# A change to a kernel

A Trainium2 kernel in Tile for eight cores. Each change is traced through the code before it is run; then its result is given, and at the end why.

## The inputs

From the reference program:

~~~python
kernel_name = 'mk_xattn_ffn_d1_seqx_r2_aa3513'
~~~

The reference program's inputs, by name, type and shape, before any split over the cores:

~~~text
x: bfloat16 [8, 512, 512]
ctx_1024: bfloat16 [8, 77, 512]
L0_xattn_Wq: bfloat16 [512, 512]
L0_xattn_bq: bfloat16 [512]
L0_xattn_Wk: bfloat16 [512, 512]
L0_xattn_bk: bfloat16 [512]
L0_xattn_Wv: bfloat16 [512, 512]
L0_xattn_bv: bfloat16 [512]
L0_xattn_Wo: bfloat16 [512, 512]
L0_xattn_bo: bfloat16 [512]
L0_ffn_ln1_weight: bfloat16 [512]
L0_ffn_ln1_bias: bfloat16 [512]
L0_ffn_ln2_weight: bfloat16 [512]
L0_ffn_ln2_bias: bfloat16 [512]
L0_ffn_qkv_weight: bfloat16 [768, 512]
L0_ffn_proj_weight: bfloat16 [512, 512]
L0_ffn_router_weight: bfloat16 [512, 8]
L0_ffn_moe_w1: bfloat16 [8, 512, 1024]
L0_ffn_moe_w2: bfloat16 [8, 1024, 512]
~~~

## The kernel

This version passes the check below. Parts that the changes do not touch are left out, as marked.

~~~python
import concourse.bass as bass
from concourse import mybir
from concourse.masks import make_identity
AF = mybir.ActivationFunctionType
OP = mybir.AluOpType
F32 = mybir.dt.float32
BF = mybir.dt.bfloat16
I32 = mybir.dt.int32
U32 = mybir.dt.uint32
ET = mybir.EngineType
AX = mybir.AxisListType
GROUP = [list(range(8))]
EPS = 1e-5
CAP = 1280.0
NEG = -1.0e30
SCALE = 1.0 / (32.0 ** 0.5)
HALF = 256
def input_shard_spec():
    return {}
def kernel(tc, ins, outs):
    nc = tc.nc
    out = outs[0]
    V, S, G, PE = nc.vector, nc.scalar, nc.gpsimd, nc.tensor
    x_rows = ins["x"].rearrange("s (q r) d -> (s q) r d", r=32)
    ctx_rows = ins["ctx_1024"].rearrange("s k d -> (s k) d")
# ... lines 26 to 39 stand in the diff
        V.memset(ones[:], 1.0)
        tri = cp.tile([128, 128], BF, name="tri")
        V.memset(tri[:], 1.0)
        G.affine_select(tri[:], tri[:], pattern=[[1, 128]], compare_op=OP.is_gt, fill=0.0, base=0, channel_multiplier=-1)
        iota256 = cp.tile([128, HALF], BF, name="iota256")
        G.iota(iota256[:], pattern=[[1, HALF]], base=0, channel_multiplier=0, allow_small_or_imprecise_dtypes=True)
        iotaf = cp.tile([128, HALF], F32, name="iotaf")
        G.iota(iotaf[:], pattern=[[1, HALF]], base=0, channel_multiplier=0, allow_small_or_imprecise_dtypes=True)
        iota8 = cp.tile([128, 8], F32, name="iota8")
        G.iota(iota8[:], pattern=[[1, 8]], base=0, channel_multiplier=0, allow_small_or_imprecise_dtypes=True)
        pi = cp.tile([128, 1], I32, name="pi")
        G.iota(pi[:], pattern=[[0, 1]], base=0, channel_multiplier=1)
        pil = cp.tile([128, 1], I32, name="pil")
        V.tensor_scalar(pil[:], pi[:], 15, None, op0=OP.bitwise_and)
        psi = cp.tile([128, 1], I32, name="psi")
        V.tensor_scalar(psi[:], pi[:], 4, None, op0=OP.arith_shift_right)
        pf = cp.tile([128, 3], F32, name="pf")
        V.tensor_copy(pf[:, 0:1], pil[:])
        V.tensor_copy(pf[:, 1:2], psi[:])
        V.tensor_copy(pf[:, 2:3], pi[:])
        cs = cp.tile([128, 8, 16], F32, name="cs")
        G.iota(cs[:], pattern=[[1, 8], [0, 16]], base=0, channel_multiplier=0, allow_small_or_imprecise_dtypes=True)
        cil = cp.tile([128, 8, 16], F32, name="cil")
        G.iota(cil[:], pattern=[[0, 8], [1, 16]], base=0, channel_multiplier=0, allow_small_or_imprecise_dtypes=True)
        V.tensor_scalar(cs[:], cs[:], pf[:, 1:2], None, op0=OP.is_ge)
        V.tensor_scalar(cil[:], cil[:], pf[:, 0:1], None, op0=OP.is_equal)
        V.tensor_tensor(cs[:], cs[:], cil[:], op=OP.mult)
        maskB = cp.tile([128, 128], BF, name="maskB")
        V.tensor_scalar(maskB[:], cs[:].rearrange("p a b -> p (a b)"), 1.0, -NEG, op0=OP.subtract, op1=OP.mult)
# ... lines 69 to 131 stand in the diff
            bq, bk = vecs[:, 0:4], vecs[:, 4:8]
            l1w, l1b, l2w, l2b = vecs[:, 8:12], vecs[:, 12:16], vecs[:, 16:20], vecs[:, 20:24]
            KW = 4 * 77
            kvm = a1.tile([128, KW + 528], BF, name="kvm")
            G.memset(kvm[:, KW:], 0.0)
            vm = kvm[:, KW:].rearrange("p (h d) -> p h d", h=16)
            G.memset(vm[0:77, :, 32:33], 1.0)
            ctxT = a1.tile([128, 4, 77], BF, name="ctxT")
            b = bank(BF, 1024)
            for k in range(4):
                PE.transpose(b[:, k * 128 : k * 128 + 77], ctx[:, k * 128 : k * 128 + 128], ident[0:77, 0:77])
            V.tensor_copy(ctxT[:], b[:, 0:512].rearrange("p (k c) -> p k c", k=4)[:, :, 0:77])
# ... lines 144 to 157 stand in the diff
            kva = a1.tile([128, 8, KW + 528], BF, name="kva")
# ... lines 159 to 194 stand in the diff
                for q in range(2):
                    a3 = av[q][:, 0:264].rearrange("p (h d) -> p h d", h=8)
                    rr = rall[:, grp, 8 * q : 8 * q + 8]
                    V.reciprocal(rr, a3[:, :, 32])
                    V.tensor_tensor(
# ... lines 200 to 209 stand in the diff
                            c = (u * 4 + m) * 64
                            PE.matmul(
# ... lines 212 to 225 stand in the diff
                        PE.matmul(
                            av[h // 8][64 * u : 64 * u + 64, (h % 8) * 33 : (h % 8) * 33 + 33],
                            pts[h % 4][:, c : c + 64],
# ... lines 229 to 286 stand in the diff
                        qkT[32 * g : 32 * g + 32, 0:4, t * 128 : t * 128 + 128], start=False, stop=True,
                    )
# ... lines 289 to 328 stand in the diff
        for t in range(4):
            V.max(m8[:, t, :], lg[:, t, :])
            V.max_index(ix[:, t, :], m8[:, t, :], lg[:, t, :])
        ixf = kp.tile([128, 4, 2], F32, name="ixf")
        V.tensor_copy(ixf[:], ix[:, :, 0:2])
        oh = [kp.tile([128, 4, 8], F32, name=f"oh{i}") for i in range(2)]
        for i in range(2):
            V.tensor_tensor(oh[i][:], iota8[:].unsqueeze(1).to_broadcast([128, 4, 8]), ixf[:, :, i : i + 1].to_broadcast([128, 4, 8]), op=OP.is_equal)
        M = kp.tile([128, 4, 8], F32, name="M")
        V.tensor_tensor(M[:], oh[0][:], oh[1][:], op=OP.add)
        Ms = kp.tile([128, 3, 8], BF, name="Ms")
        V.tensor_tensor(Ms[:, 0:2, :], M[:, bass.ds(0, 2, step=2), :], M[:, bass.ds(1, 2, step=2), :], op=OP.add)
        V.tensor_tensor(Ms[:, 2, :], Ms[:, 0, :], Ms[:, 1, :], op=OP.add)
        b = bank()
        PE.matmul(b[:, 0:16], tri[:], Ms[:, 0:2, :].rearrange("p a e -> p (a e)"), start=True, stop=True)
        PE.matmul(b[:, 16:32], ones[:], Ms[:, 0:2, :].rearrange("p a e -> p (a e)"), start=True, stop=True)
        cf = kp.tile([1, 3, 16], F32, name="cf")
        ci = kp.tile([1, 16, 3], I32, name="ci")
        V.tensor_scalar(cf[:, 0, :], b[0:1, 16:32], 1.0, None, op0=OP.max)
        V.tensor_scalar(cf[:, 1, :], b[0:1, 16:32], 128.0, 127.0, op0=OP.is_gt, op1=OP.mult)
        V.tensor_scalar(cf[:, 2, :], b[0:1, 16:32], 128.0, 511.0, op0=OP.is_gt, op1=OP.mult)
        V.tensor_scalar(cf[:, 1:3, :], cf[:, 1:3, :], 1.0, None, op0=OP.add)
        V.tensor_copy(ci[:], cf[:].rearrange("p a b -> p b a"))
        R = kp.tile([128, 4, 8], F32, name="R")
        R4 = R[:].rearrange("p (a u) e -> p a u e", u=2)
        M4 = M[:].rearrange("p (a u) e -> p a u e", u=2)
        rk = b[:, 0:16].rearrange("p (a e) -> p a e", a=2)
        V.tensor_scalar(R4[:, :, 0, :], rk, 1.0, None, op0=OP.add)
        V.tensor_tensor(R4[:, :, 1, :], R4[:, :, 0, :], M4[:, :, 0, :], op=OP.add)
        V.tensor_tensor(R[:], R[:], M[:], op=OP.mult)
        V.tensor_scalar(R[:], R[:], -1.0, None, op0=OP.add)
        allc = kp.tile([128, 8, 8], BF, name="allc")
        with tc.collective(replica_groups=GROUP, shared_outs=[allc[:]], sems=1) as cc:
            (recv,) = cc.sems
            inc = cc.remote_dma_broadcast_einops(allc[:], Ms[:, 2, :], remote_sem=recv, repeat="R p e -> S p R e")
            cc.wait_inc(recv, inc, acquire=[allc[:]])
# ... lines 365 to 367 left out
        S.activation(ee[:], dd[:], AF.Exp)
        p1 = kp.tile([128, 4, 1], F32, name="p1")
        V.tensor_scalar(p1[:], ee[:], 1.0, None, op0=OP.add)
        V.reciprocal(p1[:], p1[:])
        p2 = kp.tile([128, 4, 1], F32, name="p2")
        V.tensor_tensor(p2[:], p1[:], ee[:], op=OP.mult)
        pe_ = kp.tile([128, 4, 8], F32, name="pe_")
        V.tensor_tensor(oh[0][:], oh[0][:], p1[:].to_broadcast([128, 4, 8]), op=OP.mult)
        V.tensor_tensor(oh[1][:], oh[1][:], p2[:].to_broadcast([128, 4, 8]), op=OP.mult)
        V.tensor_tensor(pe_[:], oh[0][:], oh[1][:], op=OP.add)
        pre = kp.tile([128, 4, 8], F32, name="pre")
        V.memset(pre[:, 0, :], 0.0)
        for t in range(3):
            V.tensor_tensor(pre[:, t + 1, :], pre[:, t, :], M[:, t, :], op=OP.add)
        tot = kp.tile([128, 8], F32, name="tot")
        V.tensor_reduce(tot[:], allc[:].rearrange("p r e -> p e r"), axis=AX.X, op=OP.add)
        totb = kp.tile([128, 8], BF, name="totb")
        V.tensor_copy(totb[:], tot[:])
        lessc = kp.tile([128, 8, 8], F32, name="lessc")
        V.tensor_tensor(lessc[:], allc[:], less[:].unsqueeze(2).to_broadcast([128, 8, 8]), op=OP.mult)
        lsum = kp.tile([128, 8], F32, name="lsum")
        V.tensor_reduce(lsum[:], lessc[:].rearrange("p r e -> p e r"), axis=AX.X, op=OP.add)
        b = bank()
        PE.matmul(b[:, 0:8], tri[:], totb[:], start=True, stop=True)
        V.tensor_tensor(lsum[:], lsum[:], b[:, 0:8], op=OP.add)
        ok = kp.tile([128, 4, 8], F32, name="ok")
        V.tensor_tensor(ok[:], pre[:], lsum[:].unsqueeze(1).to_broadcast([128, 4, 8]), op=OP.add)
        V.tensor_scalar(ok[:], ok[:], CAP, None, op0=OP.is_lt)
        TW = kp.tile([128, 4, 8, 3], BF, name="TW")
        V.tensor_tensor(TW[:, :, :, 2], pe_[:], ok[:], op=OP.mult)
# ... lines 398 to 514 stand in the diff
~~~

## The check

Each version is built for the chip and then run in the instruction-level simulator with its race detector on. The run must end, and the outputs must be finite and agree with the reference within bounds. A version can fail by a data race, a semaphore race, a deadlock, NaN or inf, wrong values, a read of memory that it has not written, or a refusal by the build. The simulator fills memory that was never written with NaN and refuses most reads of bytes that still belong to an earlier tile. Tile gives a tile its slot at its first write; tiles of one tag take their slots in the order in which the code first writes them, while other ready work may be reordered; a deadlock over slots is found when the kernel is built.

## Change 1, to the kernel above

~~~diff
--- before.py
+++ after.py
@@ -26,14 +26,16 @@
     pid = nc.partition_id()
     with (
         tc.sbuf_pool(name="const", bufs=1) as cp,
-        tc.sbuf_pool(name="wts", bufs=4) as wp,
+        tc.sbuf_pool(name="wts", bufs=6) as wp,
         tc.sbuf_pool(name="keep", bufs=1) as kp,
         tc.psum_pool(name="ps", bufs=1) as pp,
     ):
         nbank = [0]
-        def bank(dtype=F32, n=512):
-            nbank[0] += 1
-            return pp.tile([128, n], dtype, name=f"b{nbank[0] % 8}")
+        def bank(dtype=F32, n=512, i=None):
+            if i is None:
+                nbank[0] = (nbank[0] + 1) % 8
+                i = nbank[0]
+            return pp.tile([128, n], dtype, name=f"b{i}")
         ident = cp.tile([128, 128], BF, name="ident")
         make_identity(nc, ident[:])
         ones = cp.tile([128, 128], BF, name="ones")
@@ -69,63 +71,50 @@
         mall = cp.tile([77, 8, 3, 4], BF, name="mall")
         V.memset(mall[:], 0.0)
         G.affine_select(mall[:], mall[:], pattern=[[4, 8], [32, 3], [1, 4]], compare_op=OP.is_ge, fill=NEG, base=0, channel_multiplier=-1)
-        maskX = cp.tile([77, 12], BF, name="maskX")
+        maskX = cp.tile([77, 64], BF, name="maskX")
+        V.memset(maskX[:], 0.0)
         pid_p = G.partition_id()
-        G.tensor_copy(maskX[:], mall[:, bass.ds(pid_p, 1), :, :].rearrange("p a b c -> p (a b c)"))
+        G.tensor_copy(maskX[:, 0:12], mall[:, bass.ds(pid_p, 1), :, :].rearrange("p a b c -> p (a b c)"))
         fall = cp.tile([128, 8, 8], F32, name="fall")
         V.memset(fall[:], 1.0)
         G.affine_select(fall[:], fall[:], pattern=[[1, 8], [-1, 8]], compare_op=OP.is_gt, fill=0.0, base=0, channel_multiplier=0)
         less = cp.tile([128, 8], F32, name="less")
         G.tensor_copy(less[:], fall[:, bass.ds(pid_p, 1), :].rearrange("p a b -> p (a b)"))
-        mhalf = cp.tile([128, 1], F32, name="mhalf")
+        mhalf = cp.tile([128, 4], F32, name="mhalf")
         V.memset(mhalf[:], -0.5)
         rows = kp.tile([24, 128], BF, name="rows")
         xt = kp.tile([128, 4, 512], BF, name="xt")
-        nc.sync.dma_start(xt[:], x_rows[:, bass.ds(pid * 4, 4), :])
-        for i, n in enumerate(["L0_xattn_bq", "L0_xattn_bk", "L0_ffn_ln1_weight", "L0_ffn_ln1_bias", "L0_ffn_ln2_weight", "L0_ffn_ln2_bias"]):
-            nc.scalar.dma_start(rows[4 * i : 4 * i + 4, :], ins[n].rearrange("(m p) -> m p", p=128))
         resid = kp.tile([128, 4, 512], F32, name="resid")
         z = kp.tile([128, 4, 512], BF, name="z")
         vecs = kp.tile([128, 24], F32, name="vecs")
         rw = kp.tile([128, 4, 8], BF, name="rw")
+        lg = kp.tile([128, 4, 8], F32, name="lg")
         with tc.sbuf_pool(name="A", bufs=1) as ap_:
-          a1_cm = tc.sbuf_pool(name="A1", bufs=1)
-          a1 = a1_cm.__enter__()
-          if True:
+            a1_cm = tc.sbuf_pool(name="A1", bufs=1)
+            a1 = a1_cm.__enter__()
             ctx = a1.tile([77, 512], BF, name="ctx")
-            nc.sync.dma_start(ctx[:], ins["ctx_1024"][bass.ds(pid, 1), :, :].rearrange("a k d -> (a k) d"))
-            wx = {}
-            for n in ["Wk", "Wv", "Wq", "Wo"]:
-                wx[n] = (ap_ if n == "Wo" else a1).tile([128, 4, 512], BF, name=n)
-                nc.sync.dma_start(wx[n][:], ins["L0_xattn_" + n].rearrange("(k p) d -> p k d", p=128))
+            wk = a1.tile([128, 4, 512], BF, name="wA")
+            wv = ap_.tile([128, 4, 512], BF, name="wB")
+            wq = a1.tile([128, 4, 512], BF, name="wq")
             bvb = ap_.tile([128, 512], BF, name="bvb")
+            bob = ap_.tile([128, 512], BF, name="bob")
+            qkvr = a1.tile([128, 6, 512], BF, name="qkvr")
+            def wview(n):
+                return ins[n].rearrange("(k p) d -> p k d", p=128)
+            qv = ins["L0_ffn_qkv_weight"].rearrange("(g c d) h -> g d c h", g=4, c=6, d=32)
+            for i, n in enumerate(["L0_xattn_bq", "L0_xattn_bk", "L0_ffn_ln1_weight", "L0_ffn_ln1_bias", "L0_ffn_ln2_weight", "L0_ffn_ln2_bias"]):
+                nc.scalar.dma_start(rows[4 * i : 4 * i + 4, :], ins[n].rearrange("(m p) -> m p", p=128))
             nc.scalar.dma_start(bvb[:], ins["L0_xattn_bv"][:].partition_broadcast(128))
-            bob = ap_.tile([128, 512], BF, name="bob")
             nc.scalar.dma_start(bob[:], ins["L0_xattn_bo"][:].partition_broadcast(128))
-            nc.scalar.dma_start(rw[:], ins["L0_ffn_router_weight"].rearrange("(k p) e -> p k e", p=128))
-            qkvr = a1.tile([128, 6, 512], BF, name="qkvr")
-            qv = ins["L0_ffn_qkv_weight"].rearrange("(g c d) h -> g d c h", g=4, c=6, d=32)
-            for g in range(4):
-                nc.sync.dma_start(qkvr[32 * g : 32 * g + 32, :, :], qv[g])
-            prr = a1.tile([128, 4, 512], BF, name="prr")
-            nc.sync.dma_start(prr[:], ins["L0_ffn_proj_weight"].rearrange("(k p) d -> p k d", p=128))
-            w1s, w2s = [], []
-            for e in range(8):
-                a = wp.tile([128, 4, 1024], BF, name="w1")
-                nc.sync.dma_start(a[:], ins["L0_ffn_moe_w1"][e].rearrange("(k p) f -> p k f", p=128))
-                b = wp.tile([128, 8, 512], BF, name="w2")
-                nc.sync.dma_start(b[:], ins["L0_ffn_moe_w2"][e].rearrange("(k p) f -> p k f", p=128))
-                w1s.append(a)
-                w2s.append(b)
-            def bnorm(src, tag):
-                st = ap_.tile([128, 6], F32, name="st" + tag)
-                V.bn_stats(st[:], src)
-                mv = ap_.tile([128, 2], F32, name="mv" + tag)
-                V.bn_aggr(mv[:], st[:])
-                r = ap_.tile([128, 1], F32, name="rs" + tag)
-                V.tensor_scalar(r[:], mv[:, 1:2], EPS, None, op0=OP.add)
-                G.tensor_tensor(r[:], r[:], mhalf[:], op=OP.pow)
-                return mv, r
+            nc.scalar.dma_start(rw[:], wview("L0_ffn_router_weight"))
+            with tc.manual_schedule(engines={ET.SP}):
+                nc.sync.dma_start(ctx[:], ins["ctx_1024"][bass.ds(pid, 1), :, :].rearrange("a k d -> (a k) d"))
+                nc.sync.dma_start(wk[:], wview("L0_xattn_Wk"))
+                nc.sync.dma_start(wv[:], wview("L0_xattn_Wv"))
+                nc.sync.dma_start(xt[:], x_rows[:, bass.ds(pid * 4, 4), :])
+                nc.sync.dma_start(wq[:], wview("L0_xattn_Wq"))
+                for g in range(4):
+                    nc.sync.dma_start(qkvr[32 * g : 32 * g + 32, :, :], qv[g])
             b = bank(BF, 1024)
             PE.transpose(b[:, 0:24], rows[:], ident[0:24, 0:24])
             V.tensor_copy(vecs[:], b[:, 0:24])
@@ -144,14 +133,14 @@
             b = bank()
             for m in range(4):
                 for k in range(4):
-                    PE.matmul(b[:, m * 77 : m * 77 + 77], wx["Wk"][:, k, m * 128 : m * 128 + 128], ctxT[:, k, :], start=(k == 0), stop=(k == 3))
+                    PE.matmul(b[:, m * 77 : m * 77 + 77], wk[:, k, m * 128 : m * 128 + 128], ctxT[:, k, :], start=(k == 0), stop=(k == 3))
             V.tensor_tensor(
                 kvm[:, 0:KW].rearrange("p (m c) -> p m c", m=4), b[:, 0:KW].rearrange("p (m c) -> p m c", m=4),
                 bk.unsqueeze(2).to_broadcast([128, 4, 77]), op=OP.add,
             )
             b = bank()
             for k in range(4):
-                PE.matmul(b[0:77, :], ctxT[:, k, :], wx["Wv"][:, k, :], start=(k == 0), stop=(k == 3))
+                PE.matmul(b[0:77, :], ctxT[:, k, :], wv[:, k, :], start=(k == 0), stop=(k == 3))
             V.tensor_tensor(
                 vm[0:77, :, 0:32], b[0:77, :].rearrange("p (h d) -> p h d", h=16), bvb[0:77, :].rearrange("p (h d) -> p h d", h=16), op=OP.add,
             )
@@ -159,36 +148,59 @@
             with tc.collective(replica_groups=GROUP, shared_outs=[kva[:]], sems=1) as cc:
                 inc = cc.remote_dma_broadcast_einops(kva[:], kvm[:], remote_sem=cc.sems[0], repeat="R p f -> S p R f")
                 cc.wait_inc(cc.sems[0], inc, acquire=[kva[:]])
+            wo = ap_.tile([128, 4, 512], BF, name="wB")
+            prr = a1.tile([128, 4, 512], BF, name="wA")
+            V.tensor_copy(wo[0:1, 0, 0:1], kvm[0:1, KW : KW + 1])
+            w1s, w2s = [], []
+            with tc.manual_schedule(engines={ET.SP}):
+                nc.sync.dma_start(wo[:], wview("L0_xattn_Wo"))
+                nc.sync.dma_start(prr[:], wview("L0_ffn_proj_weight"))
+                for e in range(8):
+                    a = wp.tile([128, 4, 1024], BF, name="w1")
+                    nc.sync.dma_start(a[:], ins["L0_ffn_moe_w1"][e].rearrange("(k p) f -> p k f", p=128))
+                    b = wp.tile([128, 8, 512], BF, name="w2")
+                    nc.sync.dma_start(b[:], ins["L0_ffn_moe_w2"][e].rearrange("(k p) f -> p k f", p=128))
+                    w1s.append(a)
+                    w2s.append(b)
+            def stats(src, mv):
+                st = ap_.tile([128, 6], F32, name=f"st{nbank[0] % 2}")
+                V.bn_stats(st[:], src)
+                V.bn_aggr(mv, st[:])
             xnT = a1.tile([128, 4, 128, 4], BF, name="xnT")
-            for t in range(4):
-                mv, r = bnorm(xt[:, t, :], f"a{t}")
-                xn = a1.tile([128, 512], BF, name=f"xn{t}")
-                V.tensor_scalar(xn[:], xt[:, t, :], mv[:, 0:1], r[:], op0=OP.subtract, op1=OP.mult)
+            mva = ap_.tile([128, 4, 2], F32, name="mva")
+            ra = ap_.tile([128, 4], F32, name="ra")
+            for t in range(4):
+                st = ap_.tile([128, 6], F32, name=f"sta{t}")
+                V.bn_stats(st[:], xt[:, t, :])
+                V.bn_aggr(mva[:, t, :], st[:])
+                if t % 2 == 1:
+                    V.tensor_scalar(ra[:, t - 1 : t + 1], mva[:, t - 1 : t + 1, 1], EPS, None, op0=OP.add)
+                    G.tensor_tensor(ra[:, t - 1 : t + 1], ra[:, t - 1 : t + 1], mhalf[:, 0:2], op=OP.pow)
+            for t in range(4):
+                xn = a1.tile([128, 512], BF, name=f"xn{t % 2}")
+                V.tensor_scalar(xn[:], xt[:, t, :], mva[:, t, 0:1], ra[:, t : t + 1], op0=OP.subtract, op1=OP.mult)
                 b = bank(BF, 1024)
                 for k in range(4):
                     PE.transpose(b[:, k * 128 : k * 128 + 128], xn[:, k * 128 : k * 128 + 128], ident[:])
-                S.copy(xnT[:, :, :, t], b[:, 0:512].rearrange("p (k c) -> p k c", k=4))
-            x1 = ap_.tile([128, 4, 512], F32, name="x1")
-            for t in range(4):
-                G.tensor_tensor(x1[:, t, :], xt[:, t, :], bob[:], op=OP.add)
+                (V.tensor_copy if t % 2 else S.copy)(xnT[:, :, :, t], b[:, 0:512].rearrange("p (k c) -> p k c", k=4))
             QT = a1.tile([128, 4, 512], BF, name="QT")
             for m in range(4):
                 b = bank()
                 for k in range(4):
-                    PE.matmul(b[:], wx["Wq"][:, k, m * 128 : m * 128 + 128], xnT[:, k, :, :].rearrange("p c t -> p (c t)"), start=(k == 0), stop=(k == 3))
-                S.activation(QT[:, m, :], b[:], AF.Identity, bias=bq[:, m : m + 1])
+                    PE.matmul(b[:], wq[:, k, m * 128 : m * 128 + 128], xnT[:, k, :, :].rearrange("p c t -> p (c t)"), start=(k == 0), stop=(k == 3))
+                if m % 2:
+                    V.tensor_scalar(QT[:, m, :], b[:], bq[:, m : m + 1], None, op0=OP.add)
+                else:
+                    S.activation(QT[:, m, :], b[:], AF.Identity, bias=bq[:, m : m + 1])
+            x1 = ap_.tile([128, 4, 512], F32, name="x1")
+            for t in range(4):
+                G.tensor_tensor(x1[:, t, :], xt[:, t, :], bob[:], op=OP.add)
             WT = ap_.tile([128, 4, 6, 128], BF, name="WT")
             for k in range(4):
                 b = bank(BF, 1024)
                 for c in range(6):
                     PE.transpose(b[:, c * 128 : c * 128 + 128], qkvr[:, c, k * 128 : k * 128 + 128], ident[:])
-                S.copy(WT[:, k, :, :].rearrange("p c d -> p (c d)"), b[:, 0:768])
-            PT = ap_.tile([128, 4, 512], BF, name="PT")
-            for m in range(4):
-                b = bank(BF, 1024)
-                for o in range(4):
-                    PE.transpose(b[:, o * 128 : o * 128 + 128], prr[:, o, m * 128 : m * 128 + 128], ident[:])
-                S.copy(PT[:, m, :], b[:, 0:512])
+                V.tensor_copy(WT[:, k, :, :].rearrange("p c d -> p (c d)"), b[:, 0:768])
             aoT = ap_.tile([128, 4, 512], BF, name="aoT")
             rall = ap_.tile([128, 8, 16], F32, name="rall")
             def normalise(av, grp, ao):
@@ -200,10 +212,11 @@
                         ao[:, 256 * q : 256 * q + 256].rearrange("p (h d) -> p h d", h=8), a3[:, :, 0:32],
                         rr.unsqueeze(2).to_broadcast([128, 8, 32]), op=OP.mult,
                     )
-            for sp in range(4):
+            def xscores(sp):
                 pts = []
                 for j in range(4):
-                    b = bank()
+                    b = bank(i=j)
+                    PE.matmul(b[0:77, :], ident[0:77, 0:77], maskX[:].unsqueeze(1).to_broadcast([77, 8, 64]), start=True, stop=False)
                     for u in range(2):
                         s = 2 * sp + u
                         for m in range(4):
@@ -212,14 +225,14 @@
                                 b[0:77, c : c + 64],
                                 kva[32 * j : 32 * j + 32, s, m * 77 : m * 77 + 77],
                                 QT[32 * j : 32 * j + 32, m, s * 64 : s * 64 + 64],
-                                start=True, stop=True,
+                                start=False, stop=(u == 1 and m == 3),
                             )
-                    bm = b[0:77, :].rearrange("p (u i) -> p u i", u=8)[:, :, 0:12]
-                    V.tensor_tensor(bm, bm, maskX[:].unsqueeze(1).to_broadcast([77, 8, 12]), op=OP.add)
-                    pt = a1.tile([77, 512], BF, name=f"pt{j}")
+                    pt = a1.tile([77, 512], BF, name=f"pt{sp % 2}{j}")
                     S.activation(pt[:], b[0:77, :], AF.Exp, scale=SCALE)
                     pts.append(pt)
-                av = [bank(), bank()]
+                return pts
+            def xvalues(sp, pts):
+                av = [bank(i=4), bank(i=5)]
                 for h in range(16):
                     for u in range(2):
                         c = (u * 4 + h // 4) * 64
@@ -229,58 +242,84 @@
                             kva[0:77, 2 * sp + u, KW + h * 33 : KW + h * 33 + 33],
                             start=True, stop=True, tile_position=(0, 64 * u),
                         )
-                ao = a1.tile([128, 512], BF, name=f"ao{sp}")
+                ao = a1.tile([128, 512], BF, name=f"ao{sp % 2}")
                 normalise(av, sp, ao)
-                b = bank(BF, 1024)
+                return ao
+            def xtrans(sp, ao):
+                b = bank(BF, 1024, i=6)
                 for m in range(4):
                     PE.transpose(b[:, m * 128 : m * 128 + 128], ao[:, m * 128 : m * 128 + 128], ident[:])
                 V.tensor_copy(aoT[:, :, sp * 128 : sp * 128 + 128], b[:, 0:512].rearrange("p (m c) -> p m c", m=4))
+            PT = ap_.tile([128, 4, 512], BF, name="PT")
+            pend = xscores(0)
+            for sp in range(4):
+                nxt = xscores(sp + 1) if sp < 3 else None
+                ao = xvalues(sp, pend)
+                b = bank(BF, 1024, i=7)
+                for o in range(4):
+                    PE.transpose(b[:, o * 128 : o * 128 + 128], prr[:, o, sp * 128 : sp * 128 + 128], ident[:])
+                V.tensor_copy(PT[:, sp, :], b[:, 0:512])
+                xtrans(sp, ao)
+                pend = nxt
             a1_cm.__exit__(None, None, None)
             a2_cm = tc.sbuf_pool(name="A2", bufs=1, reuse_waits="tile")
             a2 = a2_cm.__enter__()
             hid = ap_.tile([128, 4, 512], F32, name="hid")
             lnT = a2.tile([128, 4, 512], BF, name="lnT")
-            for t in range(4):
-                b = bank()
-                for k in range(4):
-                    PE.matmul(b[:], aoT[:, k, bass.ds(t, 128, step=4)], wx["Wo"][:, k, :], start=(k == 0), stop=(k == 3))
-                V.tensor_tensor(x1[:, t, :], b[:], x1[:, t, :], op=OP.add)
-                mv, r = bnorm(x1[:, t, :], f"b{t}")
-                V.tensor_scalar(hid[:, t, :], x1[:, t, :], mv[:, 0:1], r[:], op0=OP.subtract, op1=OP.mult)
-                r2 = ap_.tile([128, 1], F32, name=f"r2{t}")
-                V.scalar_tensor_tensor(r2[:], mv[:, 1:2], r[:], r[:], op0=OP.mult, op1=OP.mult)
-                V.tensor_scalar(r2[:], r2[:], EPS, None, op0=OP.add)
-                G.tensor_tensor(r2[:], r2[:], mhalf[:], op=OP.pow)
+            mvb = ap_.tile([128, 4, 2], F32, name="mvb")
+            rb = ap_.tile([128, 4, 2], F32, name="rb")
+            nmr = ap_.tile([128, 4], F32, name="nmr")
+            pj = []
+            for t in range(4):
+                b = bank(i=t)
+                for k in range(4):
+                    PE.matmul(b[:], aoT[:, k, bass.ds(t, 128, step=4)], wo[:, k, :], start=(k == 0), stop=(k == 3))
+                pj.append(b)
+            for t in range(4):
+                V.tensor_tensor(x1[:, t, :], pj[t][:], x1[:, t, :], op=OP.add)
+                st = ap_.tile([128, 6], F32, name=f"stb{t}")
+                V.bn_stats(st[:], x1[:, t, :])
+                V.bn_aggr(mvb[:, t, :], st[:])
+                V.tensor_scalar(rb[:, t, 0:1], mvb[:, t, 1:2], EPS, None, op0=OP.add)
+                V.tensor_scalar(rb[:, t, 1:2], mvb[:, t, 1:2], 1.0 + EPS, EPS * EPS, op0=OP.mult, op1=OP.add)
+                G.tensor_tensor(rb[:, t, :], rb[:, t, :], mhalf[:, 0:2], op=OP.pow)
+            for t in range(4):
                 ln1 = a2.tile([128, 512], BF, name=f"ln1{t}")
-                S.activation(ln1[:], hid[:, t, :], AF.Copy, scale=r2[:])
-                b = bank(BF, 1024)
+                V.tensor_scalar(ln1[:], x1[:, t, :], mvb[:, t, 0:1], rb[:, t, 1:2], op0=OP.subtract, op1=OP.mult)
+                V.tensor_scalar(nmr[:, t : t + 1], mvb[:, t, 0:1], rb[:, t, 0:1], -1.0, op0=OP.mult, op1=OP.mult)
+                b = bank(BF, 1024, i=4 + t)
                 for k in range(4):
                     PE.transpose(b[:, k * 128 : k * 128 + 128], ln1[:, k * 128 : k * 128 + 128], ident[:])
                 for k in range(4):
-                    if k < 2:
+                    if k < 1:
                         V.tensor_scalar(lnT[:, k, t * 128 : t * 128 + 128], b[:, k * 128 : k * 128 + 128], l1w[:, k : k + 1], l1b[:, k : k + 1], op0=OP.mult, op1=OP.add)
                     else:
                         S.activation(lnT[:, k, t * 128 : t * 128 + 128], b[:, k * 128 : k * 128 + 128], AF.Identity, scale=l1w[:, k : k + 1], bias=l1b[:, k : k + 1])
             qkT = a2.tile([128, 5, 512], BF, name="qkT")
-            for c in [4, 0, 1, 2, 3]:
-                b = bank()
-                for k in range(4):
-                    PE.matmul(b[:], WT[:, k, c, :], lnT[:, k, :], start=(k == 0), stop=(k == 3))
-                S.copy(qkT[:, c, :], b[:])
             VS = a2.tile([128, 4, 4, 33], BF, name="VS")
             V.memset(VS[:, :, :, 32:33], 1.0)
-            b = bank()
+            for i, c in enumerate([4, 0, 1, 2, 3]):
+                b = bank(i=i % 4)
+                for k in range(4):
+                    PE.matmul(b[:], WT[:, k, c, :], lnT[:, k, :], start=(k == 0), stop=(k == 3))
+                if i % 2:
+                    V.tensor_copy(qkT[:, c, :], b[:])
+                else:
+                    S.copy(qkT[:, c, :], b[:])
+            b = bank(i=4)
             for t in range(4):
                 for k in range(4):
                     PE.matmul(b[:, t * 128 : t * 128 + 128], lnT[:, k, t * 128 : t * 128 + 128], WT[:, k, 5, :], start=(k == 0), stop=(k == 3))
-            for t in range(4):
-                V.tensor_copy(VS[:, t, :, 0:32], b[:, t * 128 : t * 128 + 128].rearrange("p (g d) -> p g d", g=4))
-            lg = kp.tile([128, 4, 8], F32, name="lg")
+            V.tensor_copy(VS[:, :, :, 0:32], b[:].rearrange("p (t g d) -> p t g d", t=4, g=4))
+            for t in range(4):
+                S.activation(hid[:, t, :], x1[:, t, :], AF.Identity, scale=rb[:, t, 0:1], bias=nmr[:, t : t + 1])
             h1 = hid
-            for t in range(4):
+            mvc = ap_.tile([128, 4, 2], F32, name="mvc")
+            rc = ap_.tile([128, 4], F32, name="rc")
+            def sscores(t):
                 pts = []
                 for g in range(4):
-                    b = bank()
+                    b = bank(i=g)
                     PE.matmul(b[:], ident[:], maskB[:].unsqueeze(1).to_broadcast([128, 4, 128]), start=True, stop=False)
                     PE.matmul(
                         b[:], qkT[32 * g : 32 * g + 32, 4, t * 128 : t * 128 + 128],
@@ -289,40 +328,58 @@
                     pt = a2.tile([128, 512], BF, name=f"pu{t % 2}{g}")
                     S.activation(pt[:], b[:], AF.Exp, scale=SCALE)
                     pts.append(pt)
-                av = [bank(), bank()]
+                return pts
+            def svalues(t, pts):
+                av = [bank(i=4), bank(i=5)]
                 for h in range(16):
                     g, m = h // 4, h % 4
                     PE.matmul(
                         av[h // 8][:, (h % 8) * 33 : (h % 8) * 33 + 33], pts[g][:, m * 128 : m * 128 + 128], VS[:, t, g, :],
                         start=True, stop=True,
                     )
-                ao = a2.tile([128, 512], BF, name=f"ap{t}")
+                ao = a2.tile([128, 512], BF, name=f"ap{t % 2}")
                 normalise(av, 4 + t, ao)
-                b = bank(BF, 1024)
+                b = bank(BF, 1024, i=6)
                 for m in range(4):
                     PE.transpose(b[:, m * 128 : m * 128 + 128], ao[:, m * 128 : m * 128 + 128], ident[:])
-                ao2 = a2.tile([128, 4, 128], BF, name=f"ao2{t}")
-                V.tensor_copy(ao2[:].rearrange("p m c -> p (m c)"), b[:, 0:512])
-                b = bank()
+                ao2 = a2.tile([128, 4, 128], BF, name=f"ao2{t % 2}")
+                S.copy(ao2[:].rearrange("p m c -> p (m c)"), b[:, 0:512])
+                return ao2
+            def sproj(t, ao2):
+                b = bank(i=7)
                 for m in range(4):
                     PE.matmul(b[:], ao2[:, m, :], PT[:, m, :], start=(m == 0), stop=(m == 3))
                 V.tensor_tensor(h1[:, t, :], b[:], hid[:, t, :], op=OP.add)
+                st = ap_.tile([128, 6], F32, name=f"stc{t}")
+                V.bn_stats(st[:], h1[:, t, :])
+                V.bn_aggr(mvc[:, t, :], st[:])
+                V.tensor_scalar(rc[:, t : t + 1], mvc[:, t, 1:2], EPS, None, op0=OP.add)
+                G.tensor_tensor(rc[:, t : t + 1], rc[:, t : t + 1], mhalf[:, 0:1], op=OP.pow)
                 G.tensor_tensor(resid[:, t, :], h1[:, t, :], x1[:, t, :], op=OP.add)
-                mv, r = bnorm(h1[:, t, :], f"c{t}")
-                V.tensor_scalar(z[:, t, :], h1[:, t, :], mv[:, 0:1], r[:], op0=OP.subtract, op1=OP.mult)
-                b = bank(BF, 1024)
+            def slogits(t):
+                V.tensor_scalar(z[:, t, :], h1[:, t, :], mvc[:, t, 0:1], rc[:, t : t + 1], op0=OP.subtract, op1=OP.mult)
+                b = bank(BF, 1024, i=6)
                 for k in range(4):
                     PE.transpose(b[:, k * 128 : k * 128 + 128], z[:, t, k * 128 : k * 128 + 128], ident[:])
-                xT = a2.tile([128, 4, 128], BF, name=f"xT{t}")
-                for k in range(4):
-                    if k < 2:
+                xT = a2.tile([128, 4, 128], BF, name=f"xT{t % 2}")
+                for k in range(4):
+                    if k < 1:
                         V.tensor_scalar(xT[:, k, :], b[:, k * 128 : k * 128 + 128], l2w[:, k : k + 1], l2b[:, k : k + 1], op0=OP.mult, op1=OP.add)
                     else:
                         S.activation(xT[:, k, :], b[:, k * 128 : k * 128 + 128], AF.Identity, scale=l2w[:, k : k + 1], bias=l2b[:, k : k + 1])
-                b = bank()
+                b = bank(i=7)
                 for k in range(4):
                     PE.matmul(b[:, 0:8], xT[:, k, :], rw[:, k, :], start=(k == 0), stop=(k == 3))
                 V.tensor_copy(lg[:, t, :], b[:, 0:8])
+            pend = sscores(0)
+            for t in range(4):
+                nxt = sscores(t + 1) if t < 3 else None
+                ao2 = svalues(t, pend)
+                sproj(t, ao2)
+                if t > 0:
+                    slogits(t - 1)
+                pend = nxt
+            slogits(3)
             a2_cm.__exit__(None, None, None)
         m8 = kp.tile([128, 4, 8], F32, name="m8")
         ix = kp.tile([128, 4, 8], U32, name="ix")
@@ -398,117 +455,145 @@
         V.tensor_copy(TW[:, :, :, 0], pf[:, 2:3].unsqueeze(1).to_broadcast([128, 4, 8]))
         for t in range(4):
             V.memset(TW[:, t, :, 1], float(128 * (t % 2)))
-        with tc.sbuf_pool(name="B", bufs=1) as bp, tc.sbuf_pool(name="B2", bufs=2) as b2, tc.sbuf_pool(name="By", bufs=9) as by:
+        with tc.sbuf_pool(name="B", bufs=1) as bp, tc.sbuf_pool(name="By", bufs=4) as by:
             yT = [bp.tile([128, 4, HALF], BF, name=f"yT{i}") for i in range(2)]
             for i in range(2):
                 G.memset(yT[i][:], 0.0)
             every = bp.tile([128, 8, 4, 512], BF, name="every")
             out_rows = out.rearrange("s (q r) d -> (s q) r d", r=32).rearrange("p (c t) d -> p c t d", t=4)
-            weights = [(w1s, w2s, list(range(8)))]
-            for hf in range(2):
-                t0 = 2 * hf
-                if hf == 1:
-                    order = list(range(7, -1, -1))
-                    for e in order[4:]:
-                        a = wp.tile([128, 4, 1024], BF, name="w1")
-                        nc.sync.dma_start(a[:], ins["L0_ffn_moe_w1"][e].rearrange("(k p) f -> p k f", p=128))
-                        b = wp.tile([128, 8, 512], BF, name="w2")
-                        nc.sync.dma_start(b[:], ins["L0_ffn_moe_w2"][e].rearrange("(k p) f -> p k f", p=128))
-                        w1s[e], w2s[e] = a, b
-                else:
-                    order = list(range(8))
-                ys, ws = [], []
-                for n, e in enumerate(order):
-                    rp, rpt, rpw = PE.shape_register(e), PE.shape_register(8 + e), PE.shape_register(16 + e)
-                    rv, rvw = V.shape_register(e), V.shape_register(8 + e)
-                    rs = S.shape_register(e)
-                    skip = "the counts were clamped when they were stored"
-                    cv = ci[0:1, 8 * hf + e, :]
-                    _, (c, w128, w512) = nc.values_load_multi_w_load_instructions(cv, engines=[ET.PE], min_val=1, max_val=512, skip_runtime_bounds_check_because=skip)
-                    PE.move_shape([rp, rpt, rpw], [[(1, c)], [(1, w128)], [(1, w512)]])
-                    _, (c, w128, w512) = nc.values_load_multi_w_load_instructions(cv, engines=[ET.DVE], min_val=1, max_val=512, skip_runtime_bounds_check_because=skip)
-                    V.move_shape([rv, rvw], [[(1, c)], [(1, w512)]])
-                    _, (c,) = nc.values_load_multi_w_load_instructions(ci[0:1, 8 * hf + e, 0:1], engines=[ET.Activation], min_val=1, max_val=512, skip_runtime_bounds_check_because=skip)
-                    S.move_shape([rs], [[(1, c), (HALF, 2)]])
-                    ST = by.tile([128, 2, HALF], BF, name="ST")
+            skip = "the counts were clamped when they were stored"
+            steps = [(0, e) for e in range(8)] + [(1, e) for e in range(7, -1, -1)]
+            st = {}
+            def dispatch(n):
+                hf, e = steps[n]
+                d = st[n] = {}
+                q = n % 8
+                rp, rpt, rpw = PE.shape_register(q), PE.shape_register(8 + q), PE.shape_register(16 + q)
+                rv, rvw = V.shape_register(q), V.shape_register(8 + q)
+                rs = S.shape_register(q)
+                cv = ci[0:1, 8 * hf + e, :]
+                _, (c, w128, w512) = nc.values_load_multi_w_load_instructions(cv, engines=[ET.PE], min_val=1, max_val=512, skip_runtime_bounds_check_because=skip)
+                PE.move_shape([rp, rpt, rpw], [[(1, c)], [(1, w128)], [(1, w512)]])
+                _, (c, w128, w512) = nc.values_load_multi_w_load_instructions(cv, engines=[ET.DVE], min_val=1, max_val=512, skip_runtime_bounds_check_because=skip)
+                V.move_shape([rv, rvw], [[(1, c)], [(1, w512)]])
+                _, (c,) = nc.values_load_multi_w_load_instructions(ci[0:1, 8 * hf + e, 0:1], engines=[ET.Activation], min_val=1, max_val=512, skip_runtime_bounds_check_because=skip)
+                S.move_shape([rs], [[(1, c), (HALF, 2)]])
+                d.update(rp=rp, rpt=rpt, rpw=rpw, rv=rv, rvw=rvw, rs=rs, e=e, hf=hf)
+                ST = by.tile([128, 2, HALF], BF, name="ST")
+                for u in range(2):
+                    V.tensor_scalar(ST[:, u, :], iota256[:], R[:, 2 * hf + u, e : e + 1], None, op0=OP.is_equal)
+                X = bp.tile([128, 4, HALF], BF, name=f"xe{n % 2}")
+                for kk in range(2):
+                    b = bank(i=2)
+                    for k2 in range(2):
+                        k = 2 * kk + k2
+                        for u in range(2):
+                            PE.matmul(
+                                b[:, k2 * HALF : k2 * HALF + HALF].shape_from_register(rp), z[:, 2 * hf + u, k * 128 : k * 128 + 128],
+                                ST[:, u, :].shape_from_register(rp), start=(u == 0), stop=(u == 1),
+                            )
+                    for k2 in range(2):
+                        k = 2 * kk + k2
+                        V.tensor_scalar(
+                            X[:, k, :].shape_from_register(rv), b[:, k2 * HALF : k2 * HALF + HALF].shape_from_register(rv),
+                            l2w[:, k : k + 1], l2b[:, k : k + 1], op0=OP.mult, op1=OP.add,
+                        )
+                d.update(ST=ST, X=X)
+            def fc1(n):
+                d = st[n]
+                H = d["H"] = bp.tile([128, 8, HALF], BF, name=f"hT{n % 2}")
+                for ff in range(4):
+                    b = bank(i=3 + ff % 2)
+                    for f2 in range(2):
+                        f = 2 * ff + f2
+                        for k in range(4):
+                            PE.matmul(
+                                b[:, f2 * HALF : f2 * HALF + HALF].shape_from_register(d["rp"]), w1s[d["e"]][:, k, f * 128 : f * 128 + 128],
+                                d["X"][:, k, :].shape_from_register(d["rp"]), start=(k == 0), stop=(k == 3),
+                            )
+                    S.activation(
+                        H[:, 2 * ff : 2 * ff + 2, :].rearrange("p a b -> p (a b)").shape_from_register(d["rs"]),
+                        b[:].shape_from_register(d["rs"]), AF.Gelu_apprx_tanh,
+                    )
+            def fc2(n):
+                d = st[n]
+                Y = yT[n % 2]
+                for hh in range(2):
+                    b = bank(i=5 + hh)
+                    for h2 in range(2):
+                        h = 2 * hh + h2
+                        for f in range(8):
+                            PE.matmul(
+                                b[:, h2 * HALF : h2 * HALF + HALF].shape_from_register(d["rp"]), w2s[d["e"]][:, f, h * 128 : h * 128 + 128],
+                                d["H"][:, f, :].shape_from_register(d["rp"]), start=(f == 0), stop=(f == 7),
+                            )
+                    S.activation(
+                        Y[:, 2 * hh : 2 * hh + 2, :].rearrange("p a b -> p (a b)").shape_from_register(d["rs"]),
+                        b[:].shape_from_register(d["rs"]), AF.Copy,
+                    )
+            def weigh(n):
+                d = st[n]
+                hf, e = d["hf"], d["e"]
+                b = bank(i=7)
+                for j in range(2):
                     for u in range(2):
-                        V.tensor_scalar(ST[:, u, :], iota256[:], R[:, t0 + u, e : e + 1], None, op0=OP.is_equal)
-                    X = b2.tile([128, 4, HALF], BF, name="xe")
-                    for kk in range(2):
-                        b = bank()
-                        for k2 in range(2):
-                            k = 2 * kk + k2
-                            for u in range(2):
-                                PE.matmul(
-                                    b[:, k2 * HALF : k2 * HALF + HALF].shape_from_register(rp), z[:, t0 + u, k * 128 : k * 128 + 128],
-                                    ST[:, u, :].shape_from_register(rp), start=(u == 0), stop=(u == 1),
-                                )
-                        for k2 in range(2):
-                            k = 2 * kk + k2
-                            V.tensor_scalar(
-                                X[:, k, :].shape_from_register(rv), b[:, k2 * HALF : k2 * HALF + HALF].shape_from_register(rv),
-                                l2w[:, k : k + 1], l2b[:, k : k + 1], op0=OP.mult, op1=OP.add,
-                            )
-                    H = b2.tile([128, 8, HALF], BF, name="hT")
-                    for ff in range(4):
-                        b = bank()
-                        for f2 in range(2):
-                            f = 2 * ff + f2
-                            for k in range(4):
-                                PE.matmul(
-                                    b[:, f2 * HALF : f2 * HALF + HALF].shape_from_register(rp), w1s[e][:, k, f * 128 : f * 128 + 128],
-                                    X[:, k, :].shape_from_register(rp), start=(k == 0), stop=(k == 3),
-                                )
-                        S.activation(
-                            H[:, 2 * ff : 2 * ff + 2, :].rearrange("p a b -> p (a b)").shape_from_register(rs),
-                            b[:].shape_from_register(rs), AF.Gelu_apprx_tanh,
-                        )
-                    Y = yT[n % 2]
-                    for hh in range(2):
-                        b = bank()
-                        for h2 in range(2):
-                            h = 2 * hh + h2
-                            for f in range(8):
-                                PE.matmul(
-                                    b[:, h2 * HALF : h2 * HALF + HALF].shape_from_register(rp), w2s[e][:, f, h * 128 : h * 128 + 128],
-                                    H[:, f, :].shape_from_register(rp), start=(f == 0), stop=(f == 7),
-                                )
-                        S.activation(
-                            Y[:, 2 * hh : 2 * hh + 2, :].rearrange("p a b -> p (a b)").shape_from_register(rs),
-                            b[:].shape_from_register(rs), AF.Copy,
-                        )
-                    y = by.tile([128, 2, 512], BF, name="y")
-                    b = bank(BF, 1024)
-                    for h in range(4):
-                        PE.transpose(b[:, h * 128 : h * 128 + 128], Y[:, h, 0:128], ident[:])
-                    V.tensor_copy(y[:, 0, :], b[:, 0:512])
-                    b = bank(BF, 1024)
-                    for h in range(4):
-                        PE.matmul(b[:, h * 128 : h * 128 + 128].shape_from_register(rpt), Y[:, h, 128:256], ident[:].shape_from_register(rpt), start=True, stop=True, is_transpose=True)
-                    V.tensor_copy(y[:, 1, :].shape_from_register(rvw), b[:, 0:512].shape_from_register(rvw))
-                    ys.append(y)
-                    b = bank()
-                    for j in range(2):
+                        PE.matmul(b[:, 4 * j : 4 * j + 3], d["ST"][:, u, j * 128 : j * 128 + 128], TW[:, 2 * hf + u, e, :], start=(u == 0), stop=(u == 1))
+                tk = by.tile([128, 2, 3], F32, name="tk")
+                V.tensor_copy(tk[:], b[:, 0:8].rearrange("p (j c) -> p j c", j=2)[:, :, 0:3])
+                V.tensor_tensor(tk[:, :, 0:1], tk[:, :, 0:1], tk[:, :, 1:2], op=OP.add)
+                W = d["W"] = by.tile([128, 2, HALF], BF, name="W")
+                V.tensor_scalar(W[:, 0, :], iotaf[:], tk[:, 0, 0:1], tk[:, 0, 2:3], op0=OP.is_equal, op1=OP.mult)
+                G.tensor_scalar(W[:, 1, :], iotaf[:], tk[:, 1, 0:1], tk[:, 1, 2:3], op0=OP.is_equal, op1=OP.mult)
+            def back(n):
+                d = st[n]
+                Y = yT[n % 2]
+                y = d["y"] = by.tile([128, 2, 512], BF, name="y")
+                b = bank(BF, 1024, i=7)
+                for h in range(4):
+                    PE.transpose(b[:, h * 128 : h * 128 + 128], Y[:, h, 0:128], ident[:])
+                for h in range(4):
+                    PE.matmul(b[:, 512 + h * 128 : 640 + h * 128].shape_from_register(d["rpt"]), Y[:, h, 128:256], ident[:].shape_from_register(d["rpt"]), start=True, stop=True, is_transpose=True)
+                V.tensor_copy(y[:, 0, :], b[:, 0:512])
+                V.tensor_copy(y[:, 1, :].shape_from_register(d["rvw"]), b[:, 512:1024].shape_from_register(d["rvw"]))
+            acc = {}
+            def combine(n):
+                d = st.pop(n)
+                first, last = n % 8 == 0, n % 8 == 7
+                if first:
+                    acc[0], acc[1] = bank(i=0), bank(i=1)
+                for u in range(2):
+                    PE.matmul(acc[u][:], d["W"][:, 0, u * 128 : u * 128 + 128], d["y"][:, 0, :], start=first, stop=False)
+                    PE.matmul(acc[u][:].shape_from_register(d["rpw"]), d["W"][:, 1, u * 128 : u * 128 + 128], d["y"][:, 1, :].shape_from_register(d["rpw"]), start=False, stop=last)
+                if last:
+                    t0 = 2 * d["hf"]
+                    with tc.collective(replica_groups=GROUP, shared_outs=[every[:, :, t0, :], every[:, :, t0 + 1, :]], sems=2) as cc:
                         for u in range(2):
-                            PE.matmul(b[:, 4 * j : 4 * j + 3], ST[:, u, j * 128 : j * 128 + 128], TW[:, t0 + u, e, :], start=(u == 0), stop=(u == 1))
-                    tk = by.tile([128, 2, 3], F32, name="tk")
-                    V.tensor_copy(tk[:], b[:, 0:8].rearrange("p (j c) -> p j c", j=2)[:, :, 0:3])
-                    V.tensor_tensor(tk[:, :, 0:1], tk[:, :, 0:1], tk[:, :, 1:2], op=OP.add)
-                    W = by.tile([128, 2, HALF], BF, name="W")
-                    V.tensor_scalar(W[:, 0, :], iotaf[:], tk[:, 0, 0:1], tk[:, 0, 2:3], op0=OP.is_equal, op1=OP.mult)
-                    G.tensor_scalar(W[:, 1, :], iotaf[:], tk[:, 1, 0:1], tk[:, 1, 2:3], op0=OP.is_equal, op1=OP.mult)
-                    ws.append(W)
-                with tc.collective(replica_groups=GROUP, shared_outs=[every[:, :, t0, :], every[:, :, t0 + 1, :]], sems=2) as cc:
-                    for u in range(2):
-                        t = t0 + u
-                        b = bank()
-                        for n in range(8):
-                            PE.matmul(b[:], ws[n][:, 0, u * 128 : u * 128 + 128], ys[n][:, 0, :], start=(n == 0), stop=False)
-                        for n, e in enumerate(order):
-                            r1 = PE.shape_register(16 + e)
-                            PE.matmul(b[:].shape_from_register(r1), ws[n][:, 1, u * 128 : u * 128 + 128], ys[n][:, 1, :].shape_from_register(r1), start=False, stop=(n == 7))
-                        fin = bp.tile([128, 512], BF, name=f"fin{t}")
-                        V.tensor_tensor(fin[:], b[:], resid[:, t, :], op=OP.add)
-                        inc = cc.remote_dma_broadcast_einops(every[:, :, t, :], fin[:], remote_sem=cc.sems[u], repeat="R p f -> S p R f")
-                        cc.wait_inc(cc.sems[u], inc, acquire=[every[:, :, t, :]])
-                        nc.sync.dma_start(out_rows[:, :, t, :], every[:, :, t, :])
+                            t = t0 + u
+                            fin = bp.tile([128, 512], BF, name=f"fin{t}")
+                            V.tensor_tensor(fin[:], acc[u][:], resid[:, t, :], op=OP.add)
+                            inc = cc.remote_dma_broadcast_einops(every[:, :, t, :], fin[:], remote_sem=cc.sems[u], repeat="R p f -> S p R f")
+                            cc.wait_inc(cc.sems[u], inc, acquire=[every[:, :, t, :]])
+                            nc.sync.dma_start(out_rows[:, :, t, :], every[:, :, t, :])
+            def reload(e):
+                a = wp.tile([128, 4, 1024], BF, name="w1")
+                nc.sync.dma_start(a[:], ins["L0_ffn_moe_w1"][e].rearrange("(k p) f -> p k f", p=128))
+                b = wp.tile([128, 8, 512], BF, name="w2")
+                nc.sync.dma_start(b[:], ins["L0_ffn_moe_w2"][e].rearrange("(k p) f -> p k f", p=128))
+                w1s[e], w2s[e] = a, b
+            N = len(steps)
+            dispatch(0)
+            for n in range(N + 3):
+                if n + 1 < N:
+                    dispatch(n + 1)
+                if n < N:
+                    fc1(n)
+                if 1 <= n <= N:
+                    fc2(n - 1)
+                    weigh(n - 1)
+                if 2 <= n <= N + 1:
+                    back(n - 2)
+                if n >= 3:
+                    combine(n - 3)
+                if n == 7:
+                    reload(1)
+                    reload(0)
~~~

### Trace

1. Hunks in order.
   - Pools: `wts` goes from 4 to 6 slots, and `bank` takes a fixed index `i`.
   - Constants: `maskX` becomes [77,64], `mhalf` [128,4].
   - Loads: tags `wA` (Wk, then proj) and `wB` (Wv, then Wo); two SP blocks under `manual_schedule`.
   - First norm batched into `mva`/`ra`; copies move between V and S.
   - Cross attention: mask added by matmul; `xscores`/`xvalues`/`xtrans` pipelined over banks 0-7.
   - Second norm: new algebra in `rb`, `nmr`. Self attention pipelined the same way.
   - MoE: stages `dispatch`, `fc1`, `fc2`, `weigh`, `back`, `combine`, with accumulators in banks 0 and 1, `By` at 4 slots, and two reloads.

2. Does the larger `wts` still fit while A1 is open? Bytes per partition, rounded to 32:
   - const: 4384.
   - wts: 6·(8192+8192) = 98304.
   - keep: 16928 for `rows` to `lg`, plus about 2432 for routing (`dd` and `ee` are in lines left out, taken at 32 each) = 19360.
   - A: `wB` 4096, `bvb`+`bob` 2048, `x1` 8192, `WT` 6144, `aoT` 4096, `rall` 512, `PT` 4096, `hid` 8192, statistics 608 = 37984.
   - A1: `ctx` 1024, `wA` 4096, `wq` 4096, `qkvr` 6144, `kvm` 1696, `ctxT` 640, `kva` 13376, `xnT` 4096, `xn` 2048, `QT` 4096, eight `pt` 8192, `ao` 2048 = 51552.
   - The Trainium skill's SBUF page gives about 208 KiB usable after the descriptor scratch, so about 1,200 bytes remain. Tight, and dependent on that figure.
   - MoE phase: 122048 + 53248 + 4·4128 = 191808, with room.

3. Shared tags. `wo` is first written by `V.tensor_copy(wo[0:1, 0, 0:1], kvm[0:1, KW : KW + 1])`. It is a new tile of tag `wB`, so it must wait for the last `wv[:, k, :]` matmul. The `kvm` element comes from the V add into `vm`, earlier in the code. The DMA then overwrites that element, a tracked write after write. `prr` waits likewise for the Wk matmuls. Its last reader is the transpose at `sp = 3`, before `a1_cm.__exit__`. `wo` lives in `ap_`, still open at the projection.

4. Mask matmul. `PE.matmul(b[0:77, :], ident[0:77, 0:77], maskX...to_broadcast([77, 8, 64]), start=True, stop=False)` writes 512 columns on three quadrants and sets their bits. The eight score matmuls of 64 columns follow with `start=False` and add. Columns 12-63 of each 64 are zero by `V.memset(maskX[:], 0.0)`, ordered before the G copy into `0:12`. Does 0·(−1e30) spoil anything? It is a finite zero, and −1e30 is representable in bf16. The masked columns match the removed `[:, :, 0:12]` add. The full-row matmul followed by a 32-row one in a bank is also the pattern of the `maskB` lines; one K=32 row tile serves each bank, and the add depends on the mask write.

5. Cross-attention slots. Trip 0: `xscores(0)` uses banks 0-3 and `pt00..pt03`. `xscores(1)` reuses the banks after the four Exp reads and writes `pt10..pt13`. `xvalues(0)` reads `pt0*` into banks 4 and 5. `xscores(2)` rewrites `pt0*` after those reads. Trip 3 has no `nxt`. Bank 7 carries `PT`, bank 6 `xtrans`. Every new tile's predecessor has all its readers earlier in the code, so no slot cycle.

6. Second norm: is the formula equal? Before, r = (v+ε)^-½, r2 = (v·r²+ε)^-½, ln1 = (x−μ)·r·r2. The product is (v + ε(v+ε))^-½ = (v(1+ε)+ε²)^-½, which is `1.0 + EPS, EPS * EPS`. `nmr` = −μ·r makes the `hid` activation (x−μ)·r. `rb[:, t, :]` and `mhalf[:, 0:2]` are both [128,2], in SBUF, legal for G.

7. Self attention. Banks 0-3, 4-5, 6 and 7 follow the same plan, and `pu{t % 2}{g}`, `ap`, `ao2`, `xT` alternate. `hid[:, t, :]` is written before `sproj(t)` reads it. `slogits(0)` runs in trip 1, after `rc[:, 0:1]` exists; `slogits(3)` follows the loop. The merged `VS` copy has [128,4,4,32] on both sides.

8. MoE lifetimes. Iteration n runs `dispatch(n+1)`, `fc1(n)`, `fc2(n-1)`, `weigh(n-1)`, `back(n-2)`, `combine(n-3)`. `ST` lives from iteration n−1 to n+1: three tiles of four slots. `W` overlaps three, `y` two. `yT[0]`: `fc2(0)` writes at 1, `back(0)` reads at 2, `fc2(2)` writes at 3. `hT` and `xe` alternate with their readers already past. Shape register q: step n+1 against step n−3 differ by 4 modulo 8, so no live register is overwritten in code order.

9. `back` puts eight transposes in one bf16 bank: 0:512, and 512:1024 with h=3 ending at 1024. With a small count `rpt` is 1, and the copy under `rvw` reads only element 512, which h=0 wrote. Each transpose is complete in itself, so cleared bits lose nothing. V reads come after all PE writes in code, and both touch one tile in one bank, which Tile serialises.

10. Accumulators. `combine(0)` starts banks 0 and 1 with `start=first` over 512 columns; later matmuls have `start=False`. No other MoE stage uses 0 or 1 (2, 3/4, 5/6, 7). With `rpw` = 1, one written column of `y[:, 1, :]` is read. `combine(8)` takes new tiles after `fin` has read the old ones at iteration 10. The middle trip n=8 shows no clear of a running sum.

11. Weight slots: could the SP order lock? `w1` 6 and 7 wait for `fc1(0)` and `fc1(1)`, `w2` 6 and 7 for `fc2(0)` and `fc2(1)`. These need `R`, `ci` and early weights, none of them an SP load queued later. `reload(1)` and `reload(0)` at n=7: even if the slots rotate, they take those of experts 2 and 3, finished at steps 13 and 12, while the new weights are needed at 14 and 15. Does the `allc` broadcast pass through SP? The code does not show its engine; nothing printed forces it behind `w2` 7.

12. Weighing. No lost wait, stale read or clobbered sum was found, and `st` is rebound to `{}` before `dispatch` is called. The riskiest new access is the eight-step accumulation in banks 0 and 1, opened by `acc[0], acc[1] = bank(i=0), bank(i=1)` with every other stage on other indices. The margin of about 1,200 bytes and the SP ordering block are the remaining doubts. The forecast is that the version passes.

Verdict before the run: it passes the check (chance of passing: 73 in 100).

### Result

The version passed the check.

## Why change 1 passed

A near version read memory that it had not written, or went out of bounds:

~~~text
concourse.bass_interp.WorkerFailure: Worker process crashed during simulation: 5 (exit code 1), 8 (exit code 1)
Worker 5 raised RuntimeError: Attempt to read data for sbuf tensor y_3168 (id: 246) accessed memory that's potentially conflicting with
- kva_243 (line 147, id: 40)
- xnT_289 (line 169, id: 59)
(The other workers' errors are in this exception's `raised`, and on stderr.)
~~~

From that version to this one:

~~~diff
--- before.py
+++ after.py
@@ -468,5 +468,5 @@
                 hf, e = steps[n]
                 d = st[n] = {}
-                q = n % 4
+                q = n % 8
                 rp, rpt, rpw = PE.shape_register(q), PE.shape_register(8 + q), PE.shape_register(16 + q)
                 rv, rvw = V.shape_register(q), V.shape_register(8 + q)
~~~

The place most easily broken is shape-register reuse. In trip n, `dispatch(n + 1)` runs before `combine(n - 3)`, which still reads `d["y"][:, 1, :].shape_from_register(d["rpw"])`. The gap is 4 steps. With `q = n % 8` the two indices differ by 4, so they are different registers. The next reuse, by step n+1 of step n−7's registers, comes after `combine(n - 7)` in trip n−4.

With `q = n % 4` the two indices coincide. In trips 3 to 14, while `dispatch` still runs, `combine` reads under the widths of a step four later. `back` had written `y[:, 1, :]` under the step's own `rvw`, which is 1 or 512 elements by `128.0, 511.0, op0=OP.is_gt`. Where the older count is at most 128 and the newer is above it, one element was written and 512 are read.

That fits the message. The read tensor is `y_3168`, and the bytes conflict with `kva_243` and `xnT_289`, tiles of the closed pool A1. The step pair is not named; a narrow-then-wide pair on the failing workers is likely. Only `combine` was exposed: `back` lags `dispatch` by 3 steps and `fc2` by 2.

The rule comes from the code: a register must keep its step's shape until that step's last use. The refusal of stale bytes is the checker's. No chip run is shown.

The trace in hindsight. The forecast was right. Step 8 decided it: "step n+1 against step n−3 differ by 4 modulo 8", exactly the distance that the near version loses. The byte totals recount to 211584 and 191808. Step 2 guessed `dd` and `ee` from left-out lines, and step 11 left the engine of the `allc` broadcast open. The pass settles the space fit and the SP ordering for this build. Step 12 named the accumulation in banks 0 and 1 as the riskiest access, while the near run broke at the register index.

To carry over. When a loop is software-pipelined, count the steps between setting a shape register and its last use by the latest stage, and check that the index modulus exceeds that count when the setter runs first in the trip. A read width taken from a later step can exceed what its own step wrote.
